# A change to a kernel

A Trainium2 kernel in raw Bass. Each change is traced through the code before it is run; then its result is given, and at the end why.

## The inputs

From the reference program:

~~~python
kernel_name = 'mk_prb_d1_jaxref_r4_a9d5df'
~~~

The reference program's inputs, by name, type and shape:

~~~text
L0_attn_x: float32 [8, 512, 256]
L0_attn_ln1_g: float32 [256]
L0_attn_ln1_b: float32 [256]
L0_attn_ln2_g: float32 [256]
L0_attn_ln2_b: float32 [256]
L0_attn_att_time_mix: float32 [1, 1, 256]
L0_attn_att_combined_mix: float32 [1, 1, 256]
L0_attn_time_decay: float32 [256]
L0_attn_time_first: float32 [256]
L0_attn_Wk: float32 [256, 256]
L0_attn_Wv: float32 [256, 256]
L0_attn_Wr: float32 [256, 256]
L0_attn_Wo: float32 [256, 256]
L0_attn_ffn_time_mix: float32 [1, 1, 256]
L0_attn_ffn_combined_mix: float32 [1, 1, 256]
L0_attn_Fk: float32 [1024, 256]
L0_attn_Fv: float32 [256, 1024]
L0_attn_Fr: float32 [256, 256]
L0_ffn_norm_weight: float32 [256]
L0_ffn_router_weight: float32 [16, 256]
L0_ffn_router_bias: float32 [16]
L0_ffn_fc1_weight: float32 [16, 1024, 256]
L0_ffn_fc1_bias: float32 [16, 1024]
L0_ffn_fc2_weight: float32 [16, 256, 1024]
L0_ffn_fc2_bias: float32 [16, 256]
~~~

## The kernel

This version passes the check below. Parts that the changes do not touch are left out, as marked.

~~~python
import numpy as np
import concourse.bass as bass
from concourse import mybir
from contextlib import ExitStack
F32, F32R, BF16, I32 = mybir.dt.float32, mybir.dt.float32r, mybir.dt.bfloat16, mybir.dt.int32
U32 = mybir.dt.uint32
ALU, ACT, AX = mybir.AluOpType, mybir.ActivationFunctionType, mybir.AxisListType
P = 128
NSEQ, T, C = 8, 512, 256
N = NSEQ * T
CC = C // P
TT = T // P
NT = N // P
H = 4 * C
HF = H // P
E, F, CAP = 16, 1024, N // 16
FF = F // P
HALVES = CAP // P
SEG = P // E
ROW = C + E
EPS = 1e-5
# ... lines 22 to 28 stand in the diff
TILE = PCOL + 1
DIAG = TILE + NT
NCONST = DIAG + 8
def build(nc, x, params, w_proj, w_fk, w_fv, router_w, router_b, fc1, fc1_b, fc2, fc2_b, const, bits_i, bits_f, out):
    rows = nc.dram_tensor("token_rows", (N, ROW), F32).ap()
    logit_rows = nc.dram_tensor("logit_rows", (NSEQ, E, T), F32).ap()
    index_rows = nc.dram_tensor("index_rows", (E, CAP), F32).ap()
    ctx = ExitStack()
    with ctx:
        def sb(name, shape, dt=F32):
            return ctx.enter_context(nc.sbuf_tensor(name, shape, dt))
        def sem(name):
            return ctx.enter_context(nc.semaphore(name))
        prm = sb("prm", [P, 11, CC])
        cst = sb("cst", [P, NCONST])
        bit_i = sb("bit_i", [P, 48], I32)
        bit_f = sb("bit_f", [P, 48])
# ... lines 46 to 51 stand in the diff
        rwn = sb("rwn", [P, CC, E])
        rb = sb("rb", [E, 1])
        gates = sb("gates", [P, NT * E])
        xsel = sb("xsel", [P, T])
        xs = sb("xs", [P, T])
        sgn = sb("sgn", [P, 8])
        cand = sb("cand", [P, 2], I32)
        rej = sb("rej", [P, 1], I32)
# ... lines 60 to 63 left out
        st2 = sb("st2", [P, TT, 6])
# ... lines 65 to 67 left out
        hr, h32 = ([sb(f"{n}{i}", [P, T]) for i in range(2)] for n in ("hr", "h"))
# ... lines 69 to 75 left out
        wproj_h, wproj_l = (round_take(5 * CC * C).rearrange("p (w c o) -> p w c o", w=5, c=CC) for _ in range(2))
        wfk_h, wfk_l = (round_take(CC * H).rearrange("p (c o) -> p c o", c=CC) for _ in range(2))
        wfv_h, wfv_l = (round_take(HF * C).rearrange("p (f o) -> p f o", f=HF) for _ in range(2))
        xm1_h, xm1_l, xm2_h, xm2_l, y_h, y_l = (round_take(CC * T).rearrange("p (c t) -> p c t", c=CC) for _ in range(6))
        h_h, h_l = ([round_take(T) for _ in range(3)] for _ in range(2))
# ... lines 81 to 86 left out
        zT_c = zT[:, :].rearrange("p (c n) -> p c n", c=CC)
# ... lines 88 to 94 left out
        x3p = take(CC * (T + 2)).rearrange("p (c t) -> p c t", c=CC)
        xres, obuf = (take(TT * C).rearrange("p (j c) -> p j c", j=TT) for _ in range(2))
        def chunks():
            return take(CC * T).rearrange("p (c t) -> p c t", c=CC)
        thf, x4T = chunks(), chunks()
        FFN_END = at[0]
        u, xm, ek, th, kv, num, den = (chunks() for _ in range(7))
        x1p = [take(CC * (T + 2)).rearrange("p (c t) -> p c t", c=CC) for _ in range(2)]
        x2T = kv
        ap = take(CC * (T + 1)).rearrange("p (c t) -> p c t", c=CC)
        bp = take(CC * (T + 1)).rearrange("p (c t) -> p c t", c=CC)
        z2 = x4T.rearrange("p c t -> p (c t)").rearrange("p (j c) -> p j c", j=TT)
# ... lines 107 to 117 left out
        lt, ex, pt, mt = (take(NT * E) for _ in range(4))
# ... lines 119 to 141 left out
        ps = [ctx.enter_context(nc.psum_tensor(f"pair{i}", [P, 2, T], F32)) for i in range(4)]
        K_, V_, R_, O_ = ps
        const_in, proj_in, fk_in, fv_in, router_in, b1_in = (sem(n) for n in (
            "const_in", "proj_in", "fk_in", "fv_in", "router_in", "b1_in"))
        x_in = [sem(f"x_in{g}") for g in range(4)]
        dve_done, act_done = sem("dve_done"), sem("act_done")
        zero_done, var_ready, rstd_ready, var2_ready, rstd2_ready = (sem(n) for n in (
            "zero_done", "var_ready", "rstd_ready", "var2_ready", "rstd2_ready"))
        arena_b, mixing_ready = sem("arena_b"), sem("mixing_ready")
        z_ready, zT_psum, zT_ready = sem("z_ready"), sem("zT_psum"), sem("zT_ready")
        lg_psum, lg_ready = sem("lg_psum"), sem("lg_ready")
        z_stored = [sem("z_stored0"), sem("z_stored1")]
        lg_stored = [sem("lg_stored0"), sem("lg_stored1")]
        xsel_in = sem("xsel_in")
        x1_ready, u1_ready, xm1_ready, u1_used = sem("x1_ready"), sem("u1_ready"), sem("xm1_ready"), sem("u1_used")
        k_done, r_done, v_done = sem("k_done"), sem("r_done"), sem("v_done")
        ek_ready, th_ready, v_used, th_used = sem("ek_ready"), sem("th_ready"), sem("v_used"), sem("th_used")
        y_ready, wo_done, x2_ready, x2tok = sem("y_ready"), sem("wo_done"), sem("x2_ready"), sem("x2tok")
        v2_ready, r2_ready, ln2_ready = sem("v2_ready"), sem("r2_ready"), sem("ln2_ready")
        z2_ready, z2T_done, u2_ready, xm2_ready = sem("z2_ready"), sem("z2T_done"), sem("u2_ready"), sem("xm2_ready")
        fr_done, thf_ready, fk_done, relu_done, hh_ready = (sem(n) for n in (
# ... lines 163 to 172 stand in the diff
        tail_cnt, tail_psum, onehots_ready, ids_psum = (sem(n) for n in (
            "tail_cnt", "tail_psum", "onehots_ready", "ids_psum"))
        ids_ready, ids_stored, idr_in, idT_psum, idx_ready = (sem(n) for n in (
            "ids_ready", "ids_stored", "idr_in", "idT_psum", "idx_ready"))
        w1_in, w2_in, b2_in = ([sem(f"{n}_in{i}") for i in range(2)] for n in ("w1", "w2", "b2"))
        idx_g_early, idx_g_ready, idx_s_ready = sem("idx_g_early"), sem("idx_g_ready"), sem("idx_s_ready")
        rows_in = [sem("rows_in0"), sem("rows_in1")]
        w1h_ready, w1l_ready, w2h_ready, w2l_ready = (sem(n) for n in ("w1h_ready", "w1l_ready", "w2h_ready", "w2l_ready"))
        xeT_psum, xeT_ready, xeh_ready, xel_ready = (sem(n) for n in ("xeT_psum", "xeT_ready", "xeh_ready", "xel_ready"))
        fc1_done, gelu_done, heh_ready, hel_ready, fc2_done, ye_ready, yg_ready = (sem(n) for n in (
            "fc1_done", "gelu_done", "heh_ready", "hel_ready", "fc2_done", "ye_ready", "yg_ready"))
        added = sem("added")
        def product3(o, wh, wl, xh, xl, start, stop):
            nc.tensor.matmul(o, wh, xh, start=start, stop=False)
            nc.tensor.matmul(o, wh, xl, start=False, stop=False)
            return nc.tensor.matmul(o, wl, xh, start=False, stop=stop)
        class Chain:
            def __init__(self, eng, s, per_round=()):
                self.eng, self.s, self.base, self.n = eng, s, 0, 0
                self.per_round = list(per_round)
            def step(self, ins):
                self.n += 1
                return ins.then_inc(self.s, 1)
            def join(self, behind=0):
                self.eng.wait_ge(self.s, self.base + (self.n - behind))
            def link(self, ins):
                self.step(ins)
                self.join()
                return ins
            def begin(self):
                self.start, self.base, self.n = self.base + self.n, 0, 0
                self.per, self.i = self.per_round.pop(0), 0
            def round(self, i):
                assert self.i == 0 or self.n == self.per, (self.n, self.per)
                self.base, self.n, self.i = self.start + i * self.per, 0, 1
            def end(self, rounds):
                assert self.n == self.per, (self.n, self.per)
                self.base, self.n = self.start + rounds * self.per, 0
        def after(eng, signal, value):
            if not (isinstance(value, int) and value <= 0):
                eng.wait_ge(signal, value)
        def tell(eng, ins, signal, value):
            ins.then_inc(signal, 1)
            eng.wait_ge(signal, value)
        def passes(eng, chain, body):
            chain.begin()
            with eng.Fori(0, (NSEQ - 2) // 2) as j:
                for k in range(2):
                    chain.round(2 * j + k)
                    body(1 + 2 * j + k, (1 + k) % 2)
            chain.round(NSEQ - 2)
            body(NSEQ - 1, (NSEQ - 1) % 2)
# ... lines 225 to 236 left out
        def last_of(i, n):
            return isinstance(i, int) and i == n - 1
# ... lines 239 to 246 left out
        def _(sp):
# ... lines 248 to 297 left out
            for k in range(2):
                sp.dma_start(b2[k], fc2_b[k:k + 1, :].to_broadcast([P, C])).then_inc(b2_in[k], 16)
            sp.wait_ge(out_ready, NSEQ)
            sp.dma_start(out_b[NSEQ - 1], obuf).then_inc(out_stored, 16)
            with sp.Fori(1, E // 2) as j:
                for k in range(2):
                    e = 2 * j + k
                    sp.wait_ge(w1l_ready, e - 1)
                    sp.dma_start(w1[k], fc1[bass.ds(e, 1), :, :, :].rearrange("e p c f -> (e p) c f")).then_inc(w1_in[k], 16)
                    sp.wait_ge(w2l_ready, e - 1)
                    sp.dma_start(w2[k], fc2[bass.ds(e, 1), :, :, :].rearrange("e p f d -> (e p) f d")).then_inc(w2_in[k], 16)
                    sp.wait_ge(ye_ready, e - 1)
                    sp.dma_start(b2[k], fc2_b[bass.ds(e, 1), :].to_broadcast([P, C])).then_inc(b2_in[k], 16)
        @block.gpsimd
        def _(pool):
            G = nc.gpsimd
            pool.wait_ge(zero_done, 1)
            pool.wait_ge(var_ready, 1)
# ... lines 316 to 333 stand in the diff
                early = isinstance(e, int) and e < 2
                after(pool, xel_ready, 0 if early else e - 1)
                G.tensor_copy(idx_g[:, k, :], idx[:, bass.ds(2 * e, 2)]).then_inc(idx_g_early if early else idx_g_ready, 1)
                pool.wait_ge(idx_ready, 1)
                pool.wait_ge(*((idx_g_early, e + 1) if early else (idx_g_ready, e - 1)))
                for h in range(HALVES):
                    G.indirect_dma_start(out=xe[k][:, h, :], out_offset=None, in_=rows,
                                         in_offset=bass.IndirectOffsetOnAxis(ap=idx_g[:, k, h:h + 1], axis=0)).then_inc(rows_in[k], 16)
            def scatter(e, k):
                pool.wait_ge(yg_ready, e + 1)
                if first_of(e):
                    pool.wait_ge(out_stored, 16 * NSEQ)
                after(pool, added, 2 * 16 * e)
                G.tensor_copy(idx_s[:, k, :], idx[:, bass.ds(2 * e, 2)]).then_inc(idx_s_ready, 1)
                pool.wait_ge(idx_ready, 1)
                pool.wait_ge(idx_s_ready, e + 2)
                for h in range(HALVES):
                    G.indirect_dma_start(out=out, out_offset=bass.IndirectOffsetOnAxis(ap=idx_s[:, k, h:h + 1], axis=0),
                                         in_=yg[k][:, h, :], in_offset=None, compute_op=ALU.add).then_inc(added, 16)
            def w1_low(e, k):
                pool.wait_ge(w1h_ready, e + 1)
                G.tensor_tensor(w1_l[k], w1[k], w1_h[k].bitcast(F32), ALU.subtract).then_inc(w1l_ready, 1)
# ... lines 356 to 361 left out
            G.tensor_copy(idx_s[:, 0, :], idx[:, 0:2]).then_inc(idx_s_ready, 1)
            gather(0, 0)
            w1_low(0, 0)
            experts(pool, slot)
            scatter(E - 1, 1)
# ... lines 367 to 373 stand in the diff
            ch.link(A.activation(decay[:, :], decay[:, :], ACT.Exp, scale=-1.0))
            A.activation(first[:, :], prm[:, FIRST, :], ACT.Exp).then_inc(mixing_ready, 1)
            act.wait_ge(router_in, 64)
            def stage_a(b, k, early):
                pair = (K_, V_)[k]
                act.wait_ge(zT_psum, b + 1)
                A.activation(zT_c[:, :, bass.ds(b * T, T)], pair[:, :, :], ACT.Copy).then_inc(zT_ready, 1)
                act.wait_ge(lg_psum, b + 1)
                if not early:
# ... lines 383 to 403 stand in the diff
                    if f < HF:
                        if f >= 2:
                            act.wait_ge(hh_ready, b * HF + f - 1)
                        act.wait_ge(fk_done, b * HF + f + 1)
                        A.activation(hr[f % 2][:, :], K_[:, f % 2, :], ACT.Relu).then_inc(relu_done, 1)
                    if f > 0:
                        act.wait_ge(relu_done, b * HF + f)
                        g = f - 1
                        if g >= 2:
                            act.wait_ge(hl_ready, b * HF + g - 1)
                        if g >= 3:
# ... lines 415 to 457 stand in the diff
                A.activation(w_h[k], w[k], ACT.Copy).then_inc(ready, 1)
            def w1_high(e, k):
                w_high(e, k, w1, w1_h, w1_in, fc1_done, w1h_ready)
            def w2_high(e, k):
                w_high(e, k, w2, w2_h, w2_in, fc2_done, w2h_ready)
            def rows_to_channels(e, k):
                act.wait_ge(xeT_psum, e + 1)
                after(act, xel_ready, e - 1)
                for c in range(CC):
                    last = A.activation(xeT[k][:, c, :], K_[:, k, c * CAP:(c + 1) * CAP], ACT.Copy,
                                        scale=prm[:, NORM_W, c:c + 1])
                last.then_inc(xeT_ready, 1)
            def gelu(e, fp):
# ... lines 471 to 473 left out
                for i in range(2):
                    last = A.activation(he[fp % 2][:, i, :], V_[:, fp % 2, i * CAP:(i + 1) * CAP], ACT.Gelu,
                                        bias=b1f[:, bass.ds(e * FF + 2 * fp + i, 1)])
                last.then_inc(gelu_done, 1)
            def slot(e, k):
                more = not last_of(e, E)
# ... lines 480 to 496 left out
        def _(pe):
            ch = Chain(pe, act_done, [0, 0, 0])
            M = nc.tensor
            pe.wait_ge(const_in, 32)
            def stage_a(b, k, early):
                pair = (K_, V_)[k]
# ... lines 503 to 505 left out
                for j in range(TT):
                    for c in range(CC):
                        last = M.transpose(pair[:, c, j * P:(j + 1) * P], zst[k][:, j, c * P:(c + 1) * P], ident)
                last.then_inc(zT_psum, 1)
                pe.wait_ge(zT_ready, b + 1)
                if early and k == 0:
                    pe.wait_ge(rwn_ready, 1)
                if not early:
                    pe.wait_ge(lg_ready, b - 1)
                for c in range(CC):
                    last = M.matmul(R_[0:E, k, :], rwn[:, c, :], zT_c[:, c, bass.ds(b * T, T)], start=(c == 0), stop=(c == CC - 1))
                last.then_inc(lg_psum, 1)
            pairs(pe, ch, NSEQ, stage_a)
            def total():
# ... lines 520 to 540 stand in the diff
                    o = slice(m * P, (m + 1) * P)
                    last = product3(O_[:, m, :], wfv_h[:, f, o], wfv_l[:, f, o], h_h[f % 3], h_l[f % 3],
                                    start=(f == 0), stop=(f == HF - 1))
                last.then_inc(h_used, 1)
# ... lines 545 to 559 stand in the diff
                                        start=(c == 0), stop=(c == CC - 1))
                    last.then_inc(fk_done, 1)
                    if search and f % 2 == 0:
                        step_total(b, f // 2)
                    if f >= 2:
                        hidden_out(b, f - 2)
                    if not search and f == 2:
                        tail_chosen()
                    if not search and f == 4:
                        tail_positions()
                if search:
                    step_total(b, 4)
                hidden_out(b, HF - 2)
                hidden_out(b, HF - 1)
            def step_total(b, i):
                if i < STEPS:
# ... lines 576 to 604 stand in the diff
                pe.wait_ge(tail_cnt, 1)
                M.matmul(V_[:, 1, 0:2], cst[:, BLOCK:BLOCK + P], cnt[:, 0:2], start=True, stop=True)
                M.matmul(V_[:, 1, 4:6], cst[:, TRI:TRI + P], cnt[:, 0:2], start=True, stop=True).then_inc(tail_psum, 1)
            def tail_chosen():
                pe.wait_ge(tail_cnt, 2)
                M.matmul(V_[:, 1, 0:1], cst[:, TRI:TRI + P], cnt[:, 0:1], start=True, stop=True).then_inc(tail_psum, 1)
            def tail_positions():
                pe.wait_ge(tail_cnt, 3)
# ... lines 613 to 628 stand in the diff
            for n in range(NT):
                for g in range(2):
# ... lines 631 to 637 stand in the diff
                pe.wait_ge(rows_in[k], 16 * (e - k) + 32)
                after(pe, xeT_ready, e - 1)
                for c in range(CC):
                    for h in range(HALVES):
                        last = M.transpose(K_[:, k, c * CAP + h * P:c * CAP + (h + 1) * P], xe[k][:, h, c * P:(c + 1) * P], ident)
                last.then_inc(xeT_psum, 1)
            def fc1_pair(e, k, fp):
# ... lines 645 to 649 left out
                for i in range(2):
                    f = slice((2 * fp + i) * P, (2 * fp + i + 1) * P)
                    for c in range(CC):
                        last = product3(V_[:, fp % 2, i * CAP:(i + 1) * CAP], w1_h[k][:, c, f], w1_l[k][:, c, f],
                                        xe_h[k][:, c, :], xe_l[k][:, c, :], start=(c == 0), stop=(c == CC - 1))
                last.then_inc(fc1_done, 1)
            def fc2_pair(e, k, fp):
# ... lines 657 to 659 left out
                for i in range(2):
                    for h in range(HALVES):
                        t = slice(h * P, (h + 1) * P)
                        last = product3((R_, O_)[k][:, h, 0:C], he_h[fp][:, i, t], he_l[fp][:, i, t],
# ... lines 664 to 685 left out
        def _(dve):
# ... lines 687 to 689 left out
            for g in range(4):
                dve.wait_ge(x_in[g], 16)
                for t in range(8 * g, 8 * g + 8):
                    ins = V.bn_stats(st[:, t, :], xall[:, t * C:(t + 1) * C])
            ch.link(ins)
            def moments(s, mean, dif, m2, var, tmp):
# ... lines 696 to 700 left out
                ch.link(V.scalar_tensor_tensor(var, m2, 1.0 / C, tmp, ALU.mult, ALU.add))
            moments(st, stat[:, 0, :], stat[:, 1, :], stat[:, 2, :], stat[:, 7, :], stat[:, 8, :])
            V.tensor_scalar(stat[:, 3, :], stat[:, 7, :], EPS, None, ALU.add).then_inc(var_ready, 1)
            dve.wait_ge(rstd_ready, 1)
            ch.link(V.tensor_tensor(stat[:, 8, :], stat[:, 7, :], stat[:, 4, :], ALU.mult))
            ch.link(V.tensor_tensor(stat[:, 8, :], stat[:, 8, :], stat[:, 4, :], ALU.mult))
            V.tensor_scalar(stat[:, 5, :], stat[:, 8, :], EPS, None, ALU.add).then_inc(var2_ready, 1)
            dve.wait_ge(const_in, 32)
# ... lines 709 to 714 stand in the diff
            ins.then_inc(rwn_ready, 1)
            dve.wait_ge(rstd2_ready, 1)
            ch.link(V.tensor_tensor(stat[:, 8, :], stat[:, 4, :], stat[:, 6, :], ALU.mult))
            ch.link(V.scalar_tensor_tensor(stat[:, 9, :], stat[:, 0, :], -1.0, stat[:, 8, :], ALU.mult, ALU.mult))
            def stage_a(b, k, early):
# ... lines 720 to 722 left out
                for j in range(TT):
                    t = b * TT + j
                    ins = V.tensor_scalar(zst[k][:, j, :], xall[:, bass.ds(t * C, C)], stat[:, 8, bass.ds(t, 1)],
                                          stat[:, 9, bass.ds(t, 1)], ALU.mult, ALU.add)
                ins.then_inc(z_ready, 1)
# ... lines 728 to 740 left out
            for k in range(2):
                dve.wait_ge(z_stored[k], 8 * NSEQ)
                dve.wait_ge(lg_stored[k], 8 * NSEQ)
# ... lines 744 to 750 left out
            V.tensor_scalar(junk[:, :], xsel[:, :], 0.0, None, ALU.is_ge, ALU.add, accum_out=cnt[:, 0:1]).then_inc(cnt_ready, 1)
            dve.wait_ge(total_done, 1)
            ch.link(V.tensor_scalar(sgn[:, 0:1], V_[:, 0, 0:1], float(CAP), None, ALU.is_ge))
            ch.step(V.tensor_scalar(sgn[:, 1:2], sgn[:, 0:1], 2.0, -1.0, ALU.mult, ALU.add))
            ch.link(V.tensor_scalar(sgn[:, 2:3], sgn[:, 0:1], float(CAP - (N - CAP + 1)), float(N - CAP + 1), ALU.mult, ALU.add))
            ch.step(V.tensor_scalar(xs[:, :], xsel[:, :], sgn[:, 1:2], None, ALU.mult))
            ch.link(V.tensor_copy(cand[:, 0:1], bit_i[:, 0:1]))
            def count():
                V.tensor_scalar(junk[:, :], xs[:, :], cand[:, 0:1].bitcast(F32), None, ALU.is_ge, ALU.add,
                                accum_out=cnt[:, 0:1]).then_inc(cnt_ready, 1)
# ... lines 761 to 800 stand in the diff
                ch.join()
                ch.link(V.tensor_tensor(kv, num, den, ALU.mult))
# ... lines 803 to 825 stand in the diff
                tell(dve, V.tensor_tensor(x2T, V_[:, :, :], x1p[k][:, :, 1:T + 1], ALU.add), x2_ready, b + 1)
            def norm2(b):
# ... lines 828 to 834 stand in the diff
                dve.wait_ge(r2_ready, b + 1)
                tell(dve, V.scalar_tensor_tensor(sm[:, 6, :], sm[:, 0, :], -1.0, sm[:, 5, :], ALU.mult, ALU.mult), ln2_ready, b + 1)
            def threshold():
                ch.link(V.tensor_scalar(sgn[:, 3:4], cand[:, 0:1].bitcast(F32), sgn[:, 1:2], None, ALU.mult))
                ch.step(V.memset(sgn[:, 7:8], 1.0))
# ... lines 840 to 863 stand in the diff
            def per_token(v):
                return v.rearrange("p (n e) -> p n e", e=E)
            def over_experts(v):
                return v.unsqueeze(2).to_broadcast([P, NT, E])
            dve.wait_ge(tok_psum, 1)
            logits = V_[:, 0, :].rearrange("p (n e) -> p n e", e=E)
            ch.link(V.tensor_reduce(smx[:, 0, :], logits, AX.X, ALU.max))
            tell(dve, V.tensor_tensor(per_token(lt), logits, over_experts(smx[:, 0, :]), ALU.subtract), sub_ready, 1)
# ... lines 872 to 879 left out
            dve.wait_ge(exp_ready, 1)
# ... lines 881 to 907 left out
            for l in range(16):
                ch.step(V.tensor_scalar(place[:, l, :, :], per_token(pl), float(l), cst[:, PCOL:PCOL + 1], ALU.is_equal, ALU.mult))
                ins = V.tensor_scalar(onehot[:, :, :, l, :], ph.rearrange("p (n g e) -> p n g e", g=2, e=8), float(l), None, ALU.is_equal)
            ins.then_inc(onehots_ready, 1)
            ffn_end(NSEQ - 1)
            dve.wait_ge(ids_psum, 1)
            for g in range(2):
                ch.link(V.tensor_tensor(diag, V_[:, g, 0:256].rearrange("p (k e) -> p k e", e=8),
                                        cst[:, DIAG:DIAG + 8].unsqueeze(1).to_broadcast([P, 32, 8]), ALU.mult))
                ch.link(V.tensor_reduce(ids[:, g, :], diag, AX.X, ALU.add))
# ... lines 918 to 924 stand in the diff
                after(dve, fc1_done, 4 * (e - 1))
                tell(dve, V.tensor_copy(xe_h[k], xeT[k]), xeh_ready, e + 1)
                V.tensor_tensor(xe_l[k], xeT[k], xe_h[k].bitcast(F32), ALU.subtract).then_inc(xel_ready, 1)
            def split_hidden(e, fp):
# ... lines 929 to 932 left out
                V.tensor_tensor(he_l[fp], he[fp % 2], he_h[fp].bitcast(F32), ALU.subtract).then_inc(hel_ready, 1)
            def w2_low(e, k):
                dve.wait_ge(w2h_ready, e + 1)
                V.tensor_tensor(w2_l[k], w2[k], w2_h[k].bitcast(F32), ALU.subtract).then_inc(w2l_ready, 1)
            def result(e, k):
# ... lines 938 to 942 left out
                for h in range(HALVES):
                    ins = V.tensor_scalar(yg[k][:, h, :], ye[:, h, :], gate[:, k, h:h + 1], None, ALU.mult)
                tell(dve, ins, yg_ready, e + 1)
            def slot(e, k):
                more = not last_of(e, E)
# ... lines 948 to 961 left out
def kernel(**inputs):
    import concourse.bacc as bacc
    from concourse.bass_utils import run_bass_kernel_spmd
    A = {k: np.asarray(v) for k, v in inputs.items()}
# ... lines 966 to 1010 left out
~~~

## The check

Each version is built for the chip and then run in the instruction-level simulator with its race detector on. The run must end, and the outputs must be finite and agree with the reference within bounds. A version can fail by a data race, a semaphore race, a deadlock, NaN or inf, wrong values, a read of memory that it has not written, or a refusal by the build. The simulator fills memory that was never written with NaN and refuses most reads of bytes that still belong to an earlier tile.

## Change 1, to the kernel above

~~~diff
--- before.py
+++ after.py
@@ -22,7 +22,7 @@
 K_CLAMP = 60.0
 MAG_BITS = 31
 STEPS = 5
-DVE_PASS = 39
+DVE_PASS = 34
 (LN1_G, LN1_B, LN2_G, LN2_B, TM1, CM1, TM2, CM2, DECAY, FIRST, NORM_W) = range(11)
 IDENT, BLOCK, TRI = 0, P, 2 * P
 PCOL = 3 * P
@@ -46,6 +46,7 @@
         ident = cst[:, IDENT:IDENT + P]
         shift1 = sb("shift1", [P, CC])
         shift2 = sb("shift2", [P, CC])
+        gain1, bias1, gain2, bias2 = (sb(n, [P, CC]) for n in ("gain1", "bias1", "gain2", "bias2"))
         decay = sb("decay", [P, CC])
         first = sb("first", [P, CC])
         rw = sb("rw", [P, CC, E])
@@ -163,10 +164,11 @@
             "fr_done", "thf_ready", "fk_done", "relu_done", "hh_ready"))
         hl_ready, h_used = sem("hl_ready"), sem("h_used")
         clamp_ready = sem("clamp_ready")
-        x3_ready, rwn_ready = sem("x3_ready"), sem("rwn_ready")
+        rwn_ready, x4_part = sem("rwn_ready"), sem("x4_part")
+        xm1_lo, xm2_lo, y_lo = sem("xm1_lo"), sem("xm2_lo"), sem("y_lo")
         x4_ready, x4tok, out_ready = sem("x4_ready"), sem("x4tok"), sem("out_ready")
         xres_in, out_stored = sem("xres_in"), sem("out_stored")
-        cnt_ready, total_done = sem("cnt_ready"), sem("total_done")
+        cnt_ready, total_done, total_read = sem("cnt_ready"), sem("total_done"), sem("total_read")
         tok_psum, exp_ready, gates_ready, gates_stored = (sem(n) for n in (
             "tok_psum", "exp_ready", "gates_ready", "gates_stored"))
         sub_ready = sem("sub_ready")
@@ -316,18 +318,42 @@
             G.tensor_tensor(stat[:, 4, :], stat[:, 3, :], negh[:, :], ALU.pow).then_inc(rstd_ready, 1)
             pool.wait_ge(var2_ready, 1)
             G.tensor_tensor(stat[:, 6, :], stat[:, 5, :], negh[:, :], ALU.pow).then_inc(rstd2_ready, 1)
+            def low(lo, v, hi, ready, value, done):
+                pool.wait_ge(ready, value)
+                G.tensor_tensor(lo, v, hi.bitcast(F32), ALU.subtract).then_inc(done, 1)
+            def xm1_low(b):
+                for c in range(CC):
+                    low(xm1_l[:, c, :], xm[:, c, :], xm1_h[:, c, :], xm1_ready, CC * b + c + 1, xm1_lo)
+            def xm2_low(b):
+                for c in range(CC):
+                    low(xm2_l[:, c, :], xm[:, c, :], xm2_h[:, c, :], xm2_ready, CC * b + c + 1, xm2_lo)
+            def y_low(b):
+                low(y_l[:, :, :], kv, y_h[:, :, :], y_ready, b + 1, y_lo)
+            def hidden_low(b):
+                for f in range(HF):
+                    low(h_l[f % 3], h32[f % 2][:, :], h_h[f % 3], hh_ready, b * HF + f + 1, hl_ready)
+            def residual2(b):
+                pool.wait_ge(x4_part, b + 1)
+                G.tensor_tensor(x4T, x4T, x3p[:, :, 1:T + 1], ALU.add).then_inc(x4_ready, 1)
             def rstd2(b):
                 pool.wait_ge(v2_ready, b + 1)
                 G.tensor_tensor(sm[:, 5, :], sm[:, 4, :], negh[:, 0:TT], ALU.pow).then_inc(r2_ready, 1)
-            def hidden_low(b):
-                for f in range(HF):
-                    pool.wait_ge(hh_ready, b * HF + f + 1)
-                    G.tensor_tensor(h_l[f % 3], h32[f % 2][:, :], h_h[f % 3].bitcast(F32), ALU.subtract).then_inc(hl_ready, 1)
+            xm1_low(0)
+            y_low(0)
+            xm1_low(1)
             rstd2(0)
-            with pool.Fori(1, NSEQ) as b:
+            xm2_low(0)
+            def one(b, k):
                 hidden_low(b - 1)
+                y_low(b)
+                if not last_of(b, NSEQ):
+                    xm1_low(b + 1)
+                residual2(b - 1)
                 rstd2(b)
+                xm2_low(b)
+            passes(pool, Chain(pool, dve_done, [0]), one)
             hidden_low(NSEQ - 1)
+            residual2(NSEQ - 1)
             pool.wait_ge(gates_stored, 16 * TT)
             pool.wait_ge(idx_ready, 1)
             def gather(e, k):
@@ -367,7 +393,7 @@
             pool.wait_ge(added, 2 * 16 * E)
         @block.scalar
         def _(act):
-            ch = Chain(act, act_done, [0, 2])
+            ch = Chain(act, act_done, [0, 0])
             A = nc.scalar
             act.wait_ge(const_in, 32)
             ch.link(A.activation(decay[:, :], prm[:, DECAY, :], ACT.Exp))
@@ -383,21 +409,20 @@
                     act.wait_ge(lg_stored[k], 8 * (b - k))
                 A.activation(lgs[k], R_[0:E, k, :], ACT.Identity, bias=rb[:, 0:1]).then_inc(lg_ready, 1)
             pairs(act, ch, NSEQ, stage_a)
-            def mix_in(b, k):
-                for c in range(CC):
-                    ch.step(A.activation(x1p[k][:, c, 1:T + 1], zT_c[:, c, bass.ds(b * T, T)], ACT.Identity,
-                                         scale=prm[:, LN1_G, c:c + 1], bias=prm[:, LN1_B, c:c + 1]))
-                ch.join()
-                for c in range(CC):
-                    last = A.activation(u[:, c, :], x1p[k][:, c, 1:T + 1], ACT.Copy, scale=prm[:, TM1, c:c + 1])
-                last.then_inc(u1_ready, 1)
-            def attention(b):
+            def mix_in(b, k, i):
+                c, z = i // 2, zT_c[:, i // 2, bass.ds(b * T, T)]
+                if i % 2 == 0:
+                    A.activation(x1p[k][:, c, 1:T + 1], z, ACT.Identity, scale=prm[:, LN1_G, c:c + 1], bias=prm[:, LN1_B, c:c + 1])
+                else:
+                    A.activation(u[:, c, :], z, ACT.Identity, scale=gain1[:, c:c + 1], bias=bias1[:, c:c + 1]).then_inc(u1_ready, 1)
+            def keys(b):
                 act.wait_ge(clamp_ready, b + 1)
                 A.activation(ek, ek, ACT.Exp).then_inc(ek_ready, 1)
+            def receptance(b):
                 act.wait_ge(r_done, b + 1)
                 after(act, y_ready, b)
                 A.activation(th, R_[:, :, :], ACT.Tanh, scale=0.5).then_inc(th_ready, 1)
-            def ffn(b):
+            def ffn(b, between):
                 act.wait_ge(fr_done, b + 1)
                 A.activation(thf, R_[:, :, :], ACT.Tanh, scale=0.5).then_inc(thf_ready, 1)
                 for f in range(HF + 1):
@@ -415,43 +440,50 @@
                             act.wait_ge(h_used, b * HF + g - 2)
                         A.activation(h32[g % 2][:, :], hr[g % 2][:, :], ACT.Square)
                         A.activation(h_h[g % 3], hr[g % 2][:, :], ACT.Square).then_inc(hh_ready, 1)
-                    if last_of(b, NSEQ) and f == 1:
-                        act.wait_ge(sub_ready, 1)
-                        A.activation(ex, lt, ACT.Exp).then_inc(exp_ready, 1)
+                    between(f)
             def norm2(b):
                 act.wait_ge(ln2_ready, b + 1)
-                after(act, z2T_done, b)
+                after(act, x4tok, b)
                 for j in range(TT):
-                    last = A.activation(z2[:, j, :], K_[:, j // 2, (j % 2) * C:(j % 2 + 1) * C], ACT.Identity,
+                    last = A.activation(z2[:, j, :], O_[:, j // 2, (j % 2) * C:(j % 2 + 1) * C], ACT.Identity,
                                         scale=sm[:, 5, j:j + 1], bias=sm[:, 6, j:j + 1])
                 last.then_inc(z2_ready, 1)
                 act.wait_ge(z2T_done, b + 1)
                 after(act, x4_ready, b)
+                act.wait_ge(xm1_ready, CC * (b + (1 if last_of(b, NSEQ) else 2)))
                 for c in range(CC):
-                    last = A.activation(x3p[:, c, 1:T + 1], V_[:, c, :], ACT.Identity,
-                                        scale=prm[:, LN2_G, c:c + 1], bias=prm[:, LN2_B, c:c + 1])
-                last.then_inc(x3_ready, 1)
-                act.wait_ge(x3_ready, b + 1)
-                after(act, xm2_ready, b)
-                for c in range(CC):
-                    last = A.activation(u[:, c, :], x3p[:, c, 1:T + 1], ACT.Copy, scale=prm[:, TM2, c:c + 1])
-                last.then_inc(u2_ready, 1)
+                    A.activation(x3p[:, c, 1:T + 1], O_[:, c, :], ACT.Identity, scale=prm[:, LN2_G, c:c + 1], bias=prm[:, LN2_B, c:c + 1])
+                    A.activation(u[:, c, :], O_[:, c, :], ACT.Identity, scale=gain2[:, c:c + 1], bias=bias2[:, c:c + 1]).then_inc(u2_ready, 1)
             act.wait_ge(arena_b, 1)
-            mix_in(0, 0)
-            attention(0)
-            mix_in(1, 1)
+            for i in range(2 * CC):
+                mix_in(0, 0, i)
+            keys(0)
+            receptance(0)
+            act.wait_ge(xm1_ready, CC)
+            for i in range(2 * CC):
+                mix_in(1, 1, i)
+            keys(1)
             norm2(0)
+            receptance(1)
             def one(b, k):
-                attention(b)
-                last_one = isinstance(b, int)
-                if not last_one:
-                    act.wait_ge(x2_ready, b)
-                    act.wait_ge(xm1_ready, b + 1)
-                    mix_in(b + 1, 1 - k)
-                ffn(b - 1)
+                more = not last_of(b, NSEQ)
+                def between(f):
+                    if more and 3 <= f < 3 + 2 * CC:
+                        if f == 3:
+                            act.wait_ge(xm2_ready, CC * b)
+                        mix_in(b + 1, 1 - k, f - 3)
+                ffn(b - 1, between)
+                if more:
+                    keys(b + 1)
                 norm2(b)
+                if more:
+                    receptance(b + 1)
+            def softmax(f):
+                if f == 1:
+                    act.wait_ge(sub_ready, 1)
+                    A.activation(ex, lt, ACT.Exp).then_inc(exp_ready, 1)
             passes(act, ch, one)
-            ffn(NSEQ - 1)
+            ffn(NSEQ - 1, softmax)
             def w_high(e, k, w, w_h, w_in, used, ready):
                 act.wait_ge(w_in[k], 8 * (e - k) + 16)
                 after(act, used, 4 * (e - 1))
@@ -520,21 +552,28 @@
                 return M.matmul(V_[:, 0, 0:1], cst[:, BLOCK:BLOCK + P], cnt[:, 0:1], start=True, stop=True)
             pe.wait_ge(cnt_ready, 1)
             total().then_inc(total_done, 1)
-            def project(w, out_pair, sig):
+            def project(w, x_h, x_l, pair, ready, lo_ready, count, sig, per_chunk=True):
+                for m in range(CC):
+                    o = slice(m * P, (m + 1) * P)
+                    for c in range(CC):
+                        if m == 0:
+                            pe.wait_ge(ready, count - (CC - 1 - c if per_chunk else 0))
+                        M.matmul(pair[:, m, :], wproj_h[:, w, c, o], x_h[:, c, :], start=(c == 0), stop=False)
+                        M.matmul(pair[:, m, :], wproj_l[:, w, c, o], x_h[:, c, :], start=False, stop=False)
+                pe.wait_ge(lo_ready, count)
                 for m in range(CC):
                     for c in range(CC):
-                        o = slice(m * P, (m + 1) * P)
-                        last = product3(out_pair[:, m, :], wproj_h[:, w, c, o], wproj_l[:, w, c, o],
-                                        *(v[:, c, :] for v in ((y_h, y_l) if w == 3 else (xm2_h, xm2_l) if w == 4 else (xm1_h, xm1_l))),
-                                        start=(c == 0), stop=(c == CC - 1))
+                        last = M.matmul(pair[:, m, :], wproj_h[:, w, c, m * P:(m + 1) * P], x_l[:, c, :], start=False, stop=(c == CC - 1))
                 last.then_inc(sig, 1)
-            def kvr(b):
-                pe.wait_ge(xm1_ready, b + 1)
-                after(pe, z2_ready, b)
-                project(0, K_, k_done)
-                project(2, R_, r_done)
-                after(pe, u2_ready, b)
-                project(1, V_, v_done)
+            def key(b):
+                after(pe, relu_done, HF * (b - 1))
+                project(0, xm1_h, xm1_l, K_, xm1_ready, xm1_lo, CC * (b + 1), k_done)
+            def receptance(b):
+                after(pe, thf_ready, b - 1)
+                project(2, xm1_h, xm1_l, R_, xm1_ready, xm1_lo, CC * (b + 1), r_done)
+            def value(b):
+                after(pe, out_ready, b - 1)
+                project(1, xm1_h, xm1_l, V_, xm1_ready, xm1_lo, CC * (b + 1), v_done)
             def hidden_out(b, f):
                 pe.wait_ge(hl_ready, b * HF + f + 1)
                 for m in range(CC):
@@ -545,15 +584,14 @@
             def ffn(b, search):
                 if not search:
                     tail_tokens()
-                pe.wait_ge(xm2_ready, b + 1)
                 if search:
                     pe.wait_ge(th_ready, b + 2)
-                project(4, R_, fr_done)
+                project(4, xm2_h, xm2_l, R_, xm2_ready, xm2_lo, CC * (b + 1), fr_done)
                 for f in range(HF):
                     if f >= 2:
                         pe.wait_ge(relu_done, b * HF + f - 1)
                     elif search and f == 0:
-                        pe.wait_ge(ek_ready, b + 2)
+                        pe.wait_ge(clamp_ready, b + 2)
                     for c in range(CC):
                         o = slice(f * P, (f + 1) * P)
                         last = product3(K_[:, f % 2, :], wfk_h[:, c, o], wfk_l[:, c, o], xm2_h[:, c, :], xm2_l[:, c, :],
@@ -576,29 +614,28 @@
                     pe.wait_ge(cnt_ready, b * STEPS + i + 2)
                     total().then_inc(total_done, 1)
             def attention_out(b):
-                pe.wait_ge(y_ready, b + 1)
-                project(3, V_, wo_done)
+                project(3, y_h, y_l, V_, y_ready, y_lo, b + 1, wo_done, per_chunk=False)
             def to_tokens(pair, src, sig):
                 for j in range(TT):
                     for c in range(CC):
                         last = M.transpose(pair[:, j // 2, (j % 2) * C + c * P:(j % 2) * C + (c + 1) * P],
                                            src[:, c, j * P:(j + 1) * P], ident)
                 last.then_inc(sig, 1)
-            def x4_tokens(b):
+            def x4_tokens(b, pair):
                 pe.wait_ge(x4_ready, b + 1)
-                pe.wait_ge(thf_ready, b + 1)
-                to_tokens(R_, x4T, x4tok)
-            def norm2(b):
+                to_tokens(pair, x4T, x4tok)
+            def x2_tokens(b):
                 pe.wait_ge(x2_ready, b + 1)
-                after(pe, relu_done, HF * b)
-                to_tokens(K_, x2T, x2tok)
+                after(pe, x4_part, b)
+                to_tokens(O_, x2T, x2tok)
+            def z2_channels(b):
                 pe.wait_ge(z2_ready, b + 1)
                 for c in range(CC):
                     for j in range(TT):
-                        last = M.transpose(V_[:, c, j * P:(j + 1) * P], z2[:, j, c * P:(c + 1) * P], ident)
+                        last = M.transpose(O_[:, c, j * P:(j + 1) * P], z2[:, j, c * P:(c + 1) * P], ident)
                 last.then_inc(z2T_done, 1)
             def tail_tokens():
-                pe.wait_ge(x3_ready, NSEQ)
+                pe.wait_ge(out_ready, NSEQ - 1)
                 for q in range(TT):
                     last = M.transpose(V_[:, 0, q * P:(q + 1) * P], xsel[:, q * P:(q + 1) * P], ident)
                 last.then_inc(tok_psum, 1)
@@ -613,16 +650,31 @@
                 for q in range(TT):
                     last = M.transpose(V_[:, 0, q * P:(q + 1) * P], pos[:, q * P:(q + 1) * P], ident)
                 last.then_inc(tail_psum, 1)
-            kvr(0)
-            pe.wait_ge(ek_ready, 1)
+            key(0)
+            receptance(0)
+            value(0)
             attention_out(0)
-            norm2(0)
+            pe.wait_ge(clamp_ready, 1)
+            key(1)
+            x2_tokens(0)
+            pe.wait_ge(th_ready, 1)
+            receptance(1)
+            z2_channels(0)
+            value(1)
             def one(b, k):
-                kvr(b)
+                more = not last_of(b, NSEQ)
                 ffn(b - 1, True)
+                pe.wait_ge(total_read, b)
                 attention_out(b)
-                x4_tokens(b - 1)
-                norm2(b)
+                if more:
+                    key(b + 1)
+                x2_tokens(b)
+                if more:
+                    receptance(b + 1)
+                x4_tokens(b - 1, V_)
+                z2_channels(b)
+                if more:
+                    value(b + 1)
             passes(pe, ch, one)
             ffn(NSEQ - 1, False)
             pe.wait_ge(onehots_ready, 1)
@@ -631,7 +683,7 @@
                     e8 = slice(g * 8, g * 8 + 8)
                     last = M.matmul(V_[:, g, 0:256], onehot[:, n, g, :, :].rearrange("p k e -> p (k e)"), place[:, :, n, e8], start=(n == 0), stop=(n == NT - 1))
             last.then_inc(ids_psum, 1)
-            x4_tokens(NSEQ - 1)
+            x4_tokens(NSEQ - 1, R_)
             pe.wait_ge(idr_in, 16)
             M.transpose(K_[:, 1, 0:2 * E], idr, cst[0:2 * E, IDENT:IDENT + 2 * E]).then_inc(idT_psum, 1)
             def rows_to_channels(e, k):
@@ -709,6 +761,8 @@
             for sh, tm, cm in ((shift1, TM1, CM1), (shift2, TM2, CM2)):
                 ch.link(V.tensor_scalar(sh[:, :], prm[:, tm, :], -1.0, 1.0, ALU.mult, ALU.add))
                 ch.link(V.tensor_tensor(sh[:, 0:1], sh[:, 0:1], prm[:, cm, 0:1], ALU.add))
+            for out_, norm, tm in ((gain1, LN1_G, TM1), (bias1, LN1_B, TM1), (gain2, LN2_G, TM2), (bias2, LN2_B, TM2)):
+                ch.step(V.tensor_tensor(out_[:, :], prm[:, norm, :], prm[:, tm, :], ALU.mult))
             dve.wait_ge(router_in, 64)
             for c in range(CC):
                 ins = V.tensor_scalar(rwn[:, c, :], rw[:, c, :], prm[:, NORM_W, c:c + 1], None, ALU.mult)
@@ -761,40 +815,52 @@
             def decide(b, i):
                 s = (b - 1) * STEPS + i
                 dve.wait_ge(total_done, s + 2)
-                ch.link(V.tensor_scalar(rej[:, :], V_[:, 0, 0:1], sgn[:, 2:3], bit_f[:, bass.ds(s, 1)], ALU.is_lt, ALU.mult))
+                ins = V.tensor_scalar(rej[:, :], V_[:, 0, 0:1], sgn[:, 2:3], bit_f[:, bass.ds(s, 1)], ALU.is_lt, ALU.mult)
+                if i == STEPS - 1:
+                    tell(dve, ins, total_read, b)
+                else:
+                    ch.link(ins)
                 ch.link(V.scalar_tensor_tensor(cand[:, 0:1], rej[:, :], bit_i[:, bass.ds(s + 1, 1)], cand[:, 0:1],
                                                ALU.bitwise_xor, ALU.bitwise_xor))
-            def mix(b, src, u, shift, cm, hi, lo, ready):
-                ch.step(V.scalar_tensor_tensor(xm[:, 0, :], src[:, 0, 0:T], shift[:, 0:1], u[:, 0, :], ALU.mult, ALU.add))
+            def mix(b, src, u_ready, shift, cm, hi, ready):
+                dve.wait_ge(u_ready, CC * b + 1)
+                ch.link(V.scalar_tensor_tensor(xm[:, 0, :], src[:, 0, 0:T], shift[:, 0:1], u[:, 0, :], ALU.mult, ALU.add))
+                V.tensor_copy(hi[:, 0, :], xm[:, 0, :]).then_inc(ready, 1)
+                dve.wait_ge(u_ready, CC * b + 2)
                 ch.link(V.scalar_tensor_tensor(xm[:, 1, :], src[:, 1, 0:T], shift[:, 1:2], u[:, 1, :], ALU.mult, ALU.add))
                 ch.link(V.scalar_tensor_tensor(xm[:, 1, :], src[:, 1, 2:T + 2], prm[:, cm, 1:2], xm[:, 1, :], ALU.mult, ALU.add))
-                ch.link(V.tensor_copy(hi[:, :, :], xm))
-                tell(dve, V.tensor_tensor(lo[:, :, :], xm, hi[:, :, :].bitcast(F32), ALU.subtract), ready, b + 1)
-            def wkv(b, search):
+                V.tensor_copy(hi[:, 1, :], xm[:, 1, :]).then_inc(ready, 1)
+            def clamp(b):
                 dve.wait_ge(k_done, b + 1)
                 V.tensor_scalar(ek, K_[:, :, :], K_CLAMP, None, ALU.min).then_inc(clamp_ready, 1)
+            def scan(state, c, v):
+                ch.step(V.tensor_tensor_scan(state[:, c, 1:T + 1], decay[:, c:c + 1].to_broadcast([P, T]), v[:, c, :], 0.0, ALU.mult, ALU.add))
+            def scan_keys(b):
                 dve.wait_ge(ek_ready, b + 1)
+                for c in range(CC):
+                    scan(bp, c, ek)
+            def wkv(b, search):
                 dve.wait_ge(v_done, b + 1)
                 ch.link(V.tensor_tensor(kv, ek, V_[:, :, :], ALU.mult))
                 if search:
                     count()
                 for c in range(CC):
-                    ch.step(V.tensor_tensor_scan(ap[:, c, 1:T + 1], decay[:, c:c + 1].to_broadcast([P, T]), kv[:, c, :], 0.0, ALU.mult, ALU.add))
-                    ch.step(V.tensor_tensor_scan(bp[:, c, 1:T + 1], decay[:, c:c + 1].to_broadcast([P, T]), ek[:, c, :], 0.0, ALU.mult, ALU.add))
+                    scan(ap, c, kv)
+                for c in range(CC):
+                    ch.step(V.scalar_tensor_tensor(den[:, c, :], ek[:, c, :], first[:, c:c + 1], bp[:, c, 0:T], ALU.mult, ALU.add))
                 if search:
                     decide(b, 0)
                     count()
                 ch.join()
                 for c in range(CC):
                     ch.step(V.scalar_tensor_tensor(num[:, c, :], kv[:, c, :], first[:, c:c + 1], ap[:, c, 0:T], ALU.mult, ALU.add))
-                    ch.step(V.scalar_tensor_tensor(den[:, c, :], ek[:, c, :], first[:, c:c + 1], bp[:, c, 0:T], ALU.mult, ALU.add))
                 if search:
                     decide(b, 1)
                     count()
                 ch.join()
+                ch.step(V.reciprocal(den, den))
                 dve.wait_ge(th_ready, b + 1)
                 ch.step(V.scalar_tensor_tensor(num, th, 1.0, num, ALU.add, ALU.mult))
-                ch.step(V.reciprocal(den, den))
                 if search:
                     decide(b, 2)
                     count()
@@ -803,23 +869,20 @@
                 if search:
                     decide(b, 3)
                     count()
-                after(dve, wo_done, b)
-                ch.link(V.tensor_copy(y_h[:, :, :], kv))
+                V.tensor_copy(y_h[:, :, :], kv).then_inc(y_ready, 1)
                 if search:
                     decide(b, 4)
-                tell(dve, V.tensor_tensor(y_l[:, :, :], kv, y_h[:, :, :].bitcast(F32), ALU.subtract), y_ready, b + 1)
             def mix1(b, k):
-                dve.wait_ge(u1_ready, b + 1)
-                mix(b, x1p[k], u, shift1, CM1, xm1_h, xm1_l, xm1_ready)
+                after(dve, xm2_lo, CC * (b - 1))
+                mix(b, x1p[k], u1_ready, shift1, CM1, xm1_h, xm1_ready)
             def ffn_end(b):
                 dve.wait_ge(h_used, HF * (b + 1))
                 dve.wait_ge(thf_ready, b + 1)
-                ch.link(V.scalar_tensor_tensor(x4T, thf, 1.0, O_[:, :, :], ALU.add, ALU.mult))
-                tell(dve, V.tensor_tensor(x4T, x4T, x3p[:, :, 1:T + 1], ALU.add), x4_ready, b + 1)
-            def ffn_out(b):
+                V.scalar_tensor_tensor(x4T, thf, 1.0, O_[:, :, :], ALU.add, ALU.mult).then_inc(x4_part, 1)
+            def ffn_out(b, pair):
                 dve.wait_ge(x4tok, b + 1)
                 dve.wait_ge(xres_in, 16 * b + 16)
-                tell(dve, V.tensor_tensor(obuf.rearrange("p (a j) c -> p a (j c)", a=2), R_[:, :, :],
+                tell(dve, V.tensor_tensor(obuf.rearrange("p (a j) c -> p a (j c)", a=2), pair[:, :, :],
                                         xres.rearrange("p (a j) c -> p a (j c)", a=2), ALU.add), out_ready, b + 1)
             def residual1(b, k):
                 dve.wait_ge(wo_done, b + 1)
@@ -828,7 +891,7 @@
                 dve.wait_ge(x2tok, b + 1)
                 after(dve, z2_ready, b)
                 for j in range(TT):
-                    ins = V.bn_stats(st2[:, j, :], K_[:, j // 2, (j % 2) * C:(j % 2 + 1) * C])
+                    ins = V.bn_stats(st2[:, j, :], O_[:, j // 2, (j % 2) * C:(j % 2 + 1) * C])
                 ch.link(ins)
                 moments(st2, sm[:, 0, :], sm[:, 1, :], sm[:, 2, :], sm[:, 3, :], sm[:, 7, :])
                 V.tensor_scalar(sm[:, 4, :], sm[:, 3, :], EPS, None, ALU.add).then_inc(v2_ready, 1)
@@ -840,24 +903,34 @@
                 ch.step(V.tensor_scalar(gt, xsel[:, :], sgn[:, 3:4], None, ALU.is_gt, ALU.add, accum_out=cnt[:, 0:1]))
                 tell(dve, V.tensor_scalar(eq, xsel[:, :], sgn[:, 3:4], None, ALU.is_equal, ALU.add, accum_out=cnt[:, 1:2]), tail_cnt, 1)
             def mix2(b):
-                dve.wait_ge(u2_ready, b + 1)
-                mix(b, x3p, u, shift2, CM2, xm2_h, xm2_l, xm2_ready)
+                dve.wait_ge(xm1_lo, CC * (b + (1 if last_of(b, NSEQ) else 2)))
+                mix(b, x3p, u2_ready, shift2, CM2, xm2_h, xm2_ready)
             dve.wait_ge(mixing_ready, 1)
             mix1(0, 0)
+            clamp(0)
+            scan_keys(0)
             wkv(0, False)
+            dve.wait_ge(xm1_lo, CC)
             mix1(1, 1)
             residual1(0, 0)
+            clamp(1)
             norm2(0)
+            scan_keys(1)
             mix2(0)
             def one(b, k):
+                more = not last_of(b, NSEQ)
                 wkv(b, True)
-                if not isinstance(b, int):
+                if more:
                     mix1(b + 1, 1 - k)
                 ffn_end(b - 1)
                 residual1(b, k)
-                ffn_out(b - 1)
+                if more:
+                    clamp(b + 1)
                 norm2(b)
-                if last_of(b, NSEQ):
+                ffn_out(b - 1, V_)
+                if more:
+                    scan_keys(b + 1)
+                else:
                     threshold()
                 mix2(b)
             passes(dve, ch, one)
@@ -918,7 +991,7 @@
             tell(dve, V.scalar_tensor_tensor(idf, ids[:, :, 16:32], float(P), ids[:, :, 0:16], ALU.mult, ALU.add), ids_ready, 1)
             dve.wait_ge(idT_psum, 1)
             V.tensor_copy(idx[:, :], K_[:, 1, 0:2 * E]).then_inc(idx_ready, 1)
-            ffn_out(NSEQ - 1)
+            ffn_out(NSEQ - 1, R_)
             def split_rows(e, k):
                 dve.wait_ge(xeT_ready, e + 1)
                 V.tensor_copy(gate[:, k, :], xe[k][:, :, bass.ds(e + C, 1)].rearrange("p h o -> p (h o)"))
~~~

### Trace

1. Hunks in order.
- `DVE_PASS` 39 to 34. New `gain1, bias1, gain2, bias2`, [P, 2] each.
- `x3_ready` goes. `x4_part`, `xm1_lo`, `xm2_lo`, `y_lo`, `total_read` come.
- Pool takes the low halves of xm1, xm2, y and the second x4 add, and runs through `passes`.
- ACT: `mix_in` in four pieces inside `ffn`; u comes from zT/O_; z2 and x3p read O_; its pass count goes 2 to 0.
- PE: `project` does high terms then low terms; key, receptance and value run one sequence ahead; x2 and z2 transposes use O_, x4 transposes V_ in the passes and R_ for the last sequence.
- DVE: gains set up, per-chunk `mix`, `clamp` and `scan_keys` split off, new order, `ffn_out` takes a pair.

2. Does 34 hold? In a middle trip `wkv` counts kv 1, ap scans 3, den 5, decide0 7, num 9, decide1 11, reciprocal 12, th product 13, decide2 15, kv 16, decide3 18, decide4 19 (its first half is a `tell`). `mix1` gives 22, `link(ins)` of `norm2` 23, `moments` M, `scan_keys` 2, `mix2` 3: 28+M. The old trip was 23 for `wkv`, 4 for `mix1`, 1 for `ffn_end`, 1+M, 4: 33+M = 39, so M = 6 and 28+6 = 34. The ACT pass has no `ch.step` left: 0. Pool has none either. The last trip may differ, because `passes` calls no `end`.

3. Is `bp` visible to `den`? `scan_keys(b+1)` steps precede the `ch.link` of kv in the next `wkv`; that link waits for start + i·34 + 1, beyond all earlier steps. `num` follows a join that covers `ap`; reciprocal follows a join that covers `den`. For b=0 the plain `ch.join()` does the same. Closed.

4. `gain1` and `bias1`: written by DVE before `rwn_ready` and all z work. ACT reads them after its stage A, which waits for `zT_psum`, itself behind `z_ready` from later DVE instructions. VectorE is strict FIFO in the Trainium skill's SBUF/TensorE pages, and the chained setup adds semaphores behind these writes. x1p is written by an ACT instruction before the one raising `u1_ready`, as `h32` is before `h_h`.

5. `u`: u1(b+1) is written at f=3..6 of `ffn(b-1)` after `xm2_ready >= 2b`, so mix2(b-1) has read u2. u2(b) waits `xm1_ready >= 2(b+2)`: for b=0, 4; b=6, 16; b=7, 2·8 = 16. The x1p slot being reused was last read by `residual1(b-1)`, which DVE completed before mix2(b-1). Closed by the wait at f==3.

6. `xm` is now read by Pool. mix1(b+1) waits `xm2_lo >= 2b`; mix2(b) waits `xm1_lo >= 2(b+2)`, or 16 at b=7; mix1(1) has the explicit `dve.wait_ge(xm1_lo, CC)`. At b=7 no mix1 runs, yet mix2(7) follows `h_used >= 56`, and PE reached that only after `xm2_lo >= 14`. Closed.

7. `xm1_h/l`: mix1(b+1) follows `v_done >= b+1`, last of the three projections. `xm2_h/l`: mix2(b) follows `h_used >= 8b`. `y_h/l`: the removed `wo_done` wait is covered by `residual1(b-1)`. kv is overwritten by x2T after `wo_done >= b+1`, which PE raises behind `y_lo >= b+1`. Each holds.

8. PSUM K_: key(1) waits `clamp_ready 1`; key(b+1) waits `relu_done 8b`; ffn(b-1) waits `clamp_ready b+1`. ffn(7), f=0 and 1, has no direct wait, but hidden_out(6,7) waited `hl_ready 56`, which Pool raises after `hh_ready 56`, behind ACT's Relu reads. R_: receptance(1) waits `th_ready 1`; later ones wait `thf_ready b`; ffn(b-1) waits `th_ready b+1`. Before ffn(7), x4_tokens(6) waited `x4_ready 7`, which follows `thf_ready 7`.

9. V_: value(b) is read by kv before `count`, so the totals cannot overwrite it. attention_out(b) waits `total_read b`. x4_tokens(b-1) comes after x2_tokens waited `x2_ready b+1`, hence after residual1 read V_. value(b+1) waits `out_ready b`. tail_tokens waits `out_ready 7`. O_: x2_tokens waits `x4_part b`; z2_channels waits `z2_ready`, behind both DVE and ACT reads; hidden_out(b,0) follows `xm2_ready`, which follows the last u2 read.

10. `project` keeps two groups open, m=0 and m=1, before the low terms. Each m is 512 fp32, a 2 KiB bank. The Trainium skill's PSUM page clears bits only over the bank written, so neither start clears the other. The low terms use start=False, and only the last stops. Values stay the same three products.

11. z2 aliases x4T. ACT writes z2(b) after `x4tok b`. DVE writes x4T for b after `h_used 8(b+1)`, which lies behind z2_channels(b) on PE. Pool's residual2(b-1) reads x3p; ACT rewrites x3p after `x4_ready b`. thf is rewritten only after that same wait. Closed.

12. Deadlock, start: Pool xm1_low(0), key(0), clamp(0), keys(0), value(0), receptance(0), y(0), y_low(0), attention_out(0); mix1(1), xm1_low(1), residual1(0), key(1), clamp(1), keys(1); x2_tokens(0), rstd2(0), ACT z2, z2_channels(0), u2, mix2(0), xm2_low(0). Pool's order matches.
Middle trip b=3: ffn(2) needs th(3) and clamp(3), both from trip 2. Its totals need counts in wkv(3), whose v(3), ek(3), th(3) are ready. Then y_low(3), attention_out(3), mix1(4), xm1_low(4), key(4), clamp(4). x4_part 3 lets residual2(2) run before rstd2(3); norm2(3) then ffn_out(2) frees value(4). ACT keys(4), norm2(3), receptance(4) fit.
Last: DVE emits ffn_out(6) before threshold, so tail_tokens proceeds. No cycle.

13. Does the tail overwrite `xm` while Pool's xm2_low(7) still reads it? DVE writes `lt` after `tok_psum`, which PE raises before its wait on `xm2_lo 16`, so nothing printed orders them. Whether `lt` shares bytes with `xm` depends on lines 107 to 117, left out. The first expert weight loads in SP and what gates them are also left out; a wait there on `xm2_ready`, now two per sequence, would open early. No overlap can be shown.

14. Pool operands are all SBUF: xm, kv, x4T, x3p and the rounded halves, no PSUM. Subtraction into the low halves already ran there for `h_l`. The four new buffers hold 32 bytes of data per partition.

15. No fault follows from the printed lines. The riskiest new access is Pool's delayed read of `xm`, closed within passes by `after(dve, xm2_lo, CC * (b - 1))` and the `xm1_lo` wait of mix2. Only the tail in step 13 is open, as a possible race. The forecast is a pass.

Verdict before the run: it passes the check (chance of passing: 69 in 100).

### Result

The version passed the check.

## Why change 1 passed

A near version failed with a data race:

~~~text
PsumBankConflict: PSUM bank conflict (core 0): PE WRITE(pair1) and the earlier DVE READ(pair1) both use PSUM bank 2, partitions 0-31, and nothing orders them: the earlier instruction is DVE instruction #179 and engine PE is only synchronized with DVE instructions through #178.
[cut]
~~~

From that version to this one:

~~~diff
--- before.py
+++ after.py
@@ -23,5 +23,5 @@
 MAG_BITS = 31
 STEPS = 5
-DVE_PASS = 35
+DVE_PASS = 34
 (LN1_G, LN1_B, LN2_G, LN2_B, TM1, CM1, TM2, CM2, DECAY, FIRST, NORM_W) = range(11)
 IDENT, BLOCK, TRI = 0, P, 2 * P
@@ -169,5 +169,5 @@
         x4_ready, x4tok, out_ready = sem("x4_ready"), sem("x4tok"), sem("out_ready")
         xres_in, out_stored = sem("xres_in"), sem("out_stored")
-        cnt_ready, total_done = sem("cnt_ready"), sem("total_done")
+        cnt_ready, total_done, total_read = sem("cnt_ready"), sem("total_done"), sem("total_read")
         tok_psum, exp_ready, gates_ready, gates_stored = (sem(n) for n in (
             "tok_psum", "exp_ready", "gates_ready", "gates_stored"))
@@ -665,4 +665,5 @@
                 more = not last_of(b, NSEQ)
                 ffn(b - 1, True)
+                pe.wait_ge(total_read, b)
                 attention_out(b)
                 if more:
@@ -815,5 +816,9 @@
                 s = (b - 1) * STEPS + i
                 dve.wait_ge(total_done, s + 2)
-                ch.link(V.tensor_scalar(rej[:, :], V_[:, 0, 0:1], sgn[:, 2:3], bit_f[:, bass.ds(s, 1)], ALU.is_lt, ALU.mult))
+                ins = V.tensor_scalar(rej[:, :], V_[:, 0, 0:1], sgn[:, 2:3], bit_f[:, bass.ds(s, 1)], ALU.is_lt, ALU.mult)
+                if i == STEPS - 1:
+                    tell(dve, ins, total_read, b)
+                else:
+                    ch.link(ins)
                 ch.link(V.scalar_tensor_tensor(cand[:, 0:1], rej[:, :], bit_i[:, bass.ds(s + 1, 1)], cand[:, 0:1],
                                                ALU.bitwise_xor, ALU.bitwise_xor))
~~~

The delicate place is `V_`. The step totals land in `V_[:, 0, 0:1]`, `decide` reads them, and `attention_out(b)` then overwrites the pair.

The kernel before this change raised `y_ready` through the `y_l` subtraction, issued after `decide(b, 4)`. PE's wait on it therefore covered the last read. Change 1 raises `y_ready` on the `y_h` copy, before `decide(b, 4)`, and Pool's `y_lo` depends only on that copy. PE needs an order after that read, which here comes from `tell(dve, ins, total_read, b)` on the read and `pe.wait_ge(total_read, b)` before `attention_out(b)`.

The near version lacks both and used `ch.link`, which raises `dve_done`; no printed PE wait before `attention_out(b)` uses it. Its message names `PE WRITE(pair1)` against `DVE READ(pair1)` in bank 2. `pair1` is `V_`, and two banks per pair make bank 2 its first half. Likely #178 is the `y_h` copy and #179 the `rej` read; the message does not name the lines.

One chained link became a `tell`, so `DVE_PASS` falls from 35 to 34. The deciding rule, that two engines on one bank and quadrant need an order, is in the message and the Trainium skill's PSUM page, which reports an error and wrong data on the chip.

The trace in hindsight. The forecast was right. Step 9 decided it with "attention_out(b) waits `total_read` b", though it did not say that `y_ready` had moved ahead of `decide(b, 4)`, and step 15 ranked `xm` as riskier.

Step 4 is false in its source: "VectorE is strict FIFO in the Trainium skill's SBUF/TensorE pages". The TensorE and PSUM pages say so; the SBUF page does not. The later `ch.link` on `stat[:, 8, :]` waits for the four gain steps before any z work.

Recounted: 28 + M and 33 + M with M = 6 give 34 and 39; four [P, 2] fp32 buffers hold 32 bytes of data per partition.

Step 13 rested on left-out lines. The run reports no race there, whether by layout or by an order not printed.

To carry over. When a change raises a ready signal earlier on an engine, list the PSUM reads that used to precede it, and check that the engine overwriting that bank still waits for each of them.
